# A change to a kernel

A Trainium2 kernel in raw Bass. Each change is traced through the code before it is run; then its result is given, and at the end why.

## The inputs

The reference program's inputs, by name, type and shape:

~~~text
x: float32 [32, 128, 128]
ctx_768: float32 [32, 128, 96]
L0_attn_Wqkv: float32 [128, 384]
L0_attn_bqkv: float32 [384]
L0_attn_Wln: float32 [128, 128]
L0_attn_bln: float32 [128]
L0_xattn_Wq: float32 [128, 128]
L0_xattn_bq: float32 [128]
L0_xattn_Wk: float32 [96, 128]
L0_xattn_bk: float32 [128]
L0_xattn_Wv: float32 [96, 128]
L0_xattn_bv: float32 [128]
L0_xattn_Wo: float32 [128, 128]
L0_xattn_bo: float32 [128]
L0_ffn_router_w: float32 [7, 128]
L0_ffn_routing_bias: float32 [7]
L0_ffn_sw1: float32 [352, 128]
L0_ffn_sw2: float32 [128, 352]
L0_ffn_sw3: float32 [352, 128]
L0_ffn_ew1: float32 [7, 352, 128]
L0_ffn_ew2: float32 [7, 128, 352]
L0_ffn_ew3: float32 [7, 352, 128]
L1_attn_Wq: float32 [128, 128]
L1_attn_Wk: float32 [128, 128]
L1_attn_Wv: float32 [128, 128]
L1_attn_Wo: float32 [128, 128]
L1_xattn_Wq: float32 [128, 128]
L1_xattn_Wk: float32 [96, 128]
L1_xattn_Wv: float32 [96, 128]
L1_xattn_Wo: float32 [128, 128]
L1_ffn_router: float32 [128, 8]
L1_ffn_experts_gate: float32 [8, 128, 64]
L1_ffn_experts_up: float32 [8, 128, 64]
L1_ffn_experts_down: float32 [8, 64, 128]
L1_ffn_shared_gate: float32 [128, 128]
L1_ffn_shared_up: float32 [128, 128]
L1_ffn_shared_down: float32 [128, 128]
~~~

## The kernel

This version passes the check below. Parts that the changes do not touch are left out, as marked.

~~~python
from contextlib import ExitStack
import numpy as np
import concourse.bass as bass
from concourse import mybir
B, N, C, CTX = 32, 128, 128, 96
SEQS = 4
GROUPS = B // SEQS
T = SEQS * N
H, D = 16, 8
NJ, NG = 4, 4
WIN = 64
E0, I0 = 7, 352
E1, I1, S1 = 8, 64, 128
SCALE = D ** -0.5
DVE_STEPS = 49
EPS_LN = 1e-5
EPS_SUM = 1e-7
EPS_NORM2 = 1e-24
MASKED = -1e30
SLOT = 32
CHUNKS0 = [(0, 128), (128, 128), (256, 96)]
def _ranges(parts):
    at, out = 0, {}
    for name, n in parts:
        out[name] = (at, at + n)
        at += n
    return out, at
SPLIT, SPLIT_COLS = _ranges(
    [(f"{a}_{w}", 128) for a in ("X0", "A1", "X1") for w in ("q", "k")]
    + [(f"F0_{w}{e}", I0) for e in range(E0 + 1) for w in ("gate", "up")]
    + [("F1_gate", S1 + E1 * I1), ("F1_up", S1 + E1 * I1)])
PLAIN, PLAIN_COLS = _ranges(
    [("A0_qkv", 3 * C), ("A0_out", C)]
    + [(f"{a}_{w}", n) for a in ("X0", "A1", "X1") for w, n in (("v", C), ("o", NJ * C))]
    + [("F0_router", 8), ("F1_router", 8)]
    + [(f"F0_down{e}", 3 * C) for e in range(E0 + 1)]
    + [("F1_down", 5 * C)])
CONST, CONST_COLS = _ranges(
    [("ident", 128), ("sum", NJ * SLOT), ("spread", NJ * 128), ("first", 8),
     ("A0_bqkv", 3 * C), ("A0_bout", C), ("X0_bv", C), ("X0_bo", C), ("F0_brouter", 8),
     ("X0_bq", 1), ("X0_bk", 1), ("A0_bv", 1), ("one", 1)])
MASK_COLS = 2 * NG * N + N
# ... lines 43 to 47 left out
def counts(rounds):
    return sum(len(c) for c, _ in rounds), sum(len(e) for _, e in rounds)
class Signal:
    def __init__(self, sem, per, base=0):
        self.sem, self.per, self.base = sem, per, base
    def at(self, it, count):
        return it * self.per + self.base + count
def decoder_kernel(nc, x_d, ctx_d, split_d, plain_d, const_d, mask_d, out_d):
    f32, f32r, bf16 = mybir.dt.float32, mybir.dt.float32r, mybir.dt.bfloat16
    ALU = mybir.AluOpType
    ACT = mybir.ActivationFunctionType
    AX = mybir.AxisListType.X
    ctx = ExitStack()
    with ctx:
        def sb(name, shape, dt=f32):
            return ctx.enter_context(nc.sbuf_tensor(name, shape, dt))
        def sig(name, per=1):
            return Signal(ctx.enter_context(nc.semaphore(name)), per)
        shared = {}
        def block_sig(name, own, per):
            if name not in shared:
                shared[name] = [ctx.enter_context(nc.semaphore(name)), 0]
            sem, used = shared[name]
            shared[name][1] += own
            assert used + own <= per
            return Signal(sem, per, used)
# ... lines 74 to 76 left out
        const = sb("const", [128, CONST_COLS])
        masks = sb("masks", [128, MASK_COLS], bf16)
        STAGE = 960
        att_buf = sb("att_buf", [128, 4 * T])
        stage = att_buf[:, 0:2 * STAGE].rearrange("p (i n) -> p i n", i=2)
        big = sb("big", [128, 8 * T])
        half = sb("half", [128, 8])
        wsum = sb("wsum", [128, 4])
        def W(name, rows=128):
            a, b = PLAIN[name]
            return plain[0:rows, a:b]
        def K(name):
            a, b = CONST[name]
            return const[:, a:b]
        ident = K("ident")
# ... lines 92 to 111 left out
        k_lo = sb("k_lo", [128, T], f32r)
        q_stack = sb("q_stack", [128, NG, T], f32r)
        k_stack = sb("k_stack", [128, NG, T], f32r)
        zero_row = sb("zero_row", [4, NG * T])
        v_pad = sb("v_pad", [128, SEQS, H, SLOT])
        row_max = sb("row_max", [128, 2, H])
        maxT = sb("maxT", [H, 2, N], f32r)
        probs = big[:].rearrange("p (i j g n) -> p i j g n", i=2, j=NJ, g=NG)
        num = att_buf[:, 0:2 * T].rearrange("p (i n) -> p i n", i=2)
        rden = sb("rden", [128, 2, N])
        attT = att_buf[:, 2 * T:4 * T].rearrange("p (i j n) -> p i j n", i=2, j=NJ)
        qkv = big[:, 0:3 * T].rearrange("p (b c) -> p b c", b=SEQS)
        sq = big[:, 3 * T:5 * T].rearrange("p (b i c) -> p b i c", b=SEQS, i=2)
        sqn = big[:, 5 * T:7 * T].rearrange("p (b i c) -> p b i c", b=SEQS, i=2)
        sq4 = sb("sq4", [128, SEQS, 2, C])
        ssum = sb("ssum", [128, SEQS, 2])
        rsum = sb("rsum", [128, SEQS, 2])
        qn2 = sb("qn2", [128, SEQS])
# ... lines 130 to 142 left out
        bank = [ctx.enter_context(nc.psum_tensor(f"bank{i}", [128, 512], f32)) for i in range(8)]
        Y = bank[7]
# ... lines 145 to 160 left out
            def __init__(s):
                s.stats = block_sig("ln_stats", 1, 6)
                s.rstd = block_sig("ln_rstd", 1, 6)
                s.x = block_sig("ln_x", 1, 6)
        class Tr:
            def __init__(s, split):
                s.ps = block_sig("xT_ps", 1, 6)
                s.f = block_sig("xT_f", 1, 6)
                if split:
                    s.hi = block_sig("xT_hi", 1, 5)
                    s.lo = block_sig("xT_lo", 1, 5)
        class Att:
            def __init__(s, name, windowed, biased, cross):
# ... lines 174 to 176 left out
                s.k_hi, s.k_lo = block_sig("att_k_hi", 1, 3), block_sig("att_k_lo", 1, 3)
                s.v_sb = block_sig("att_v_sb", 1, 3)
                s.stacked = block_sig("att_stacked", 7 * 16, 3 * 7 * 16)
                s.s_ps = block_sig("att_s_ps", SEQS * NJ, 3 * SEQS * NJ)
                s.max = block_sig("att_max", SEQS * NJ, 3 * SEQS * NJ)
                s.m_ps = block_sig("att_m_ps", SEQS, 3 * SEQS)
                s.m_sb = block_sig("att_m_sb", SEQS, 3 * SEQS)
                s.m_in = [block_sig(f"att_m_in{i}", 16 * SEQS // 2, 3 * 16 * SEQS // 2) for i in range(2)]
                s.t_ps = block_sig("att_t_ps", SEQS * NJ, 3 * SEQS * NJ)
                s.exp = block_sig("att_exp", SEQS * NJ, 3 * SEQS * NJ)
                s.pv = block_sig("att_pv", SEQS, 3 * SEQS)
                s.num = block_sig("att_num", SEQS, 3 * SEQS)
                s.rden = block_sig("att_rden", SEQS, 3 * SEQS)
                s.rden_ps = block_sig("att_rden_ps", SEQS, 3 * SEQS)
                s.att = block_sig("att_att", SEQS, 3 * SEQS)
                s.y = block_sig("att_y", 1, 3)
        class Ffn:
            def __init__(s, name, rounds):
                s.name, s.rounds = name, rounds
                s.chunks, s.experts = counts(rounds)
                chunks, experts = (p + q for p, q in zip(counts(ROUNDS0), counts(ROUNDS1)))
                s.r_ps = block_sig("ffn_r_ps", 1, 2)
                s.r_arg = block_sig("ffn_r_arg", 1, 2)
                s.r_exp = block_sig("ffn_r_exp", 1, 2)
                s.up = block_sig("ffn_up", s.chunks, chunks)
                s.act = block_sig("ffn_act", s.chunks, chunks)
                s.hid = block_sig("ffn_hid", s.chunks, chunks)
                s.down = block_sig("ffn_down", s.experts, experts)
                s.comb = block_sig("ffn_comb", s.experts, experts)
# ... lines 206 to 226 left out
        X0 = Att("x0", False, True, True)
        A1 = Att("a1", True, False, False)
        X1 = Att("x1", False, False, True)
        F0 = Ffn("f0", ROUNDS0)
        F1 = Ffn("f1", ROUNDS1)
        LN = {n: Ln() for n in ("a0", "x0", "f0", "a1", "x1", "f1")}
        TR = {n: Tr(n != "a0") for n in ("a0", "x0", "f0", "a1", "x1", "f1")}
        BEFORE = {"x0": "a0", "f0": "x0", "a1": "f0", "x1": "a1", "f1": "x1"}
# ... lines 235 to 238 left out
        def _(sp):
            def load_x(first):
                sp.dma_start(x_in[:], x_d[bass.ds(first, SEQS)].rearrange("b n c -> n b c")).then_inc(x_loaded.sem, 16)
            def load_c(first):
                sp.dma_start(c_in[:], ctx_d[bass.ds(first, SEQS)].rearrange("b n c -> n b c")).then_inc(c_loaded.sem, 16)
            sp.dma_start(const[:], const_d).then_inc(ld_const.sem, 16)
            sp.dma_start(masks[:], mask_d).then_inc(ld_const.sem, 16)
            sp.dma_start(plain[:], plain_d).then_inc(ld_const.sem, 16)
            for n in range(n_stages):
                if n >= 2:
                    sp.wait_ge(st_lo.sem, n - 1)
                sp.dma_start(stage[:, n % 2, :], split_d[:, n * STAGE:(n + 1) * STAGE]).then_inc(ld_stage[n % 2].sem, 16)
            def attention(s, it):
                sp.wait_ge(s.q_hi.sem, s.q_hi.at(it, 1))
                sp.dma_start(q_stack[0::4].bitcast(f32), q_hi[:].bitcast(f32)).then_inc(s.stacked.sem, 16)
                sp.dma_start(q_stack[1::4].bitcast(f32), q_hi[:].bitcast(f32)).then_inc(s.stacked.sem, 16)
                sp.dma_start(q_stack[3::32].bitcast(f32).rearrange("p g t -> p (g t)"), zero_row[:]).then_inc(s.stacked.sem, 16)
                sp.wait_ge(s.k_hi.sem, s.k_hi.at(it, 1))
                sp.dma_start(k_stack[0::4].bitcast(f32), k_hi[:].bitcast(f32)).then_inc(s.stacked.sem, 16)
                sp.dma_start(k_stack[2::4].bitcast(f32), k_hi[:].bitcast(f32)).then_inc(s.stacked.sem, 16)
                sp.wait_ge(s.q_lo.sem, s.q_lo.at(it, 1))
                sp.dma_start(q_stack[2::4].bitcast(f32), q_lo[:].bitcast(f32)).then_inc(s.stacked.sem, 16)
                sp.wait_ge(s.k_lo.sem, s.k_lo.at(it, 1))
                sp.dma_start(k_stack[1::4].bitcast(f32), k_lo[:].bitcast(f32)).then_inc(s.stacked.sem, 16)
                for b in range(SEQS):
                    sp.wait_ge(s.m_sb.sem, s.m_sb.at(it, b + 1))
                    sp.dma_start(q_stack[3::32, :, b * N:(b + 1) * N].bitcast(f32), maxT[:, b % 2, :].bitcast(f32)).then_inc(s.m_in[b % 2].sem, 16)
            load_x(0)
            load_c(0)
# ... lines 268 to 283 left out
        def _(pe):
            mm = nc.tensor.matmul
            def split_matmul(out, wname, c0, n, hi, lo, rows=128):
                a = SPLIT[wname][0] + c0
                wh, wl = w_hi[0:rows, a:a + n], w_lo[0:rows, a:a + n]
                mm(out, wh, lo[:], start=True, stop=False)
                mm(out, wl, hi[:], start=False, stop=False)
                return mm(out, wh, hi[:], start=False, stop=True)
            def transpose_x(s, src):
                for b in range(SEQS):
                    last = nc.tensor.transpose(bank[6][:, b * N:(b + 1) * N], src[:, b, :], ident)
                last.then_inc(s.ps.sem, 1)
# ... lines 296 to 320 left out
            def attention(s, t, it):
# ... lines 322 to 327 left out
                if s.name == "x0":
                    pe.wait_ge(cT_l.sem, cT_l.at(it, 1))
                split_matmul(bank[1][:], name + "_k", 0, 128, kv_hi, kv_lo, rows).then_inc(s.k_ps.sem, 1)
                pe.wait_ge(t.f.sem, t.f.at(it, 1))
                for b in range(SEQS):
                    last = mm(bank[2][:, b * C:(b + 1) * C], kv_f[:, b * N:(b + 1) * N], W(name + "_v", rows), start=True, stop=True)
                last.then_inc(s.v_ps.sem, 1)
                def scores(b):
                    for j in range(NJ):
                        u = b * NJ + j
                        if u == 0:
                            pe.wait_ge(s.stacked.sem, s.stacked.at(it, 7 * 16))
                        if u >= 2:
                            pe.wait_ge(s.max.sem, s.max.at(it, u - 1))
                        p = bank[u % 2]
                        if s.windowed:
                            mm(p[:], masks[:, 2 * NG * N:], masks[:, 0:NG * N], start=True, stop=False)
                        for g in range(NG):
                            last = mm(p[:, g * N:(g + 1) * N], q_stack[SLOT * j:SLOT * (j + 1), g, b * N:(b + 1) * N],
                                      k_stack[SLOT * j:SLOT * (j + 1), g, b * N:(b + 1) * N],
                                      start=not s.windowed, stop=not s.windowed or g == NG - 1)
                        last.then_inc(s.s_ps.sem, 1)
                def transpose_max(b):
                    pe.wait_ge(s.max.sem, s.max.at(it, NJ * (b + 1)))
                    if b >= 1:
                        pe.wait_ge(s.m_sb.sem, s.m_sb.at(it, b))
                    nc.tensor.transpose(bank[6][0:H, 0:N], row_max[:, b % 2, :], ident).then_inc(s.m_ps.sem, 1)
                def scores_T(b):
                    pe.wait_ge(s.m_in[b % 2].sem, s.m_in[b % 2].at(it, 16 * (b // 2 + 1)))
                    for j in range(NJ):
                        u = b * NJ + j
                        if u == 0:
                            pe.wait_ge(s.v_sb.sem, s.v_sb.at(it, 1))
                        if u >= 2:
                            pe.wait_ge(s.exp.sem, s.exp.at(it, u - 1))
                        p = bank[2 + u % 2]
                        if s.windowed:
                            mm(p[:], masks[:, 2 * NG * N:], masks[:, NG * N:2 * NG * N], start=True, stop=False)
                        for g in range(NG):
                            last = mm(p[:, g * N:(g + 1) * N], k_stack[SLOT * j:SLOT * (j + 1), g, b * N:(b + 1) * N],
                                      q_stack[SLOT * j:SLOT * (j + 1), g, b * N:(b + 1) * N],
                                      start=not s.windowed, stop=not s.windowed or g == NG - 1)
                        last.then_inc(s.t_ps.sem, 1)
                def probs_v(b):
                    pe.wait_ge(s.exp.sem, s.exp.at(it, NJ * (b + 1)))
                    if b >= 1:
                        pe.wait_ge(s.num.sem, s.num.at(it, b))
                        pe.wait_ge(s.rden.sem, s.rden.at(it, b))
                        pe.wait_ge(s.att.sem, s.att.at(it, b))
                    a = CONST["sum"][0]
                    for j in range(NJ):
                        for g in range(NG):
                            mm(bank[4][SLOT * g:SLOT * (g + 1), j * N:(j + 1) * N], v_pad[:, b, 4 * j + g, :], probs[:, b % 2, j, g, :], start=True, stop=True)
                    for j in range(NJ):
                        for g in range(NG):
                            last = mm(bank[5][SLOT * g:SLOT * (g + 1), 0:N], const[:, a + SLOT * j:a + SLOT * (j + 1)], probs[:, b % 2, j, g, :],
                                      start=j == 0, stop=j == NJ - 1, skip_group_check=True)
                    last.then_inc(s.pv.sem, 1)
                def spread_and_project(b):
                    pe.wait_ge(s.rden.sem, s.rden.at(it, b + 1))
                    a = CONST["spread"][0]
                    for j in range(NJ):
                        last = mm(bank[5][:, j * N:(j + 1) * N], const[:, a + 128 * j:a + 128 * (j + 1)], rden[:, b % 2, :], start=True, stop=True)
                    last.then_inc(s.rden_ps.sem, 1)
                def project(b):
                    pe.wait_ge(s.att.sem, s.att.at(it, b + 1))
                    wo = W(name + "_o")
                    for j in range(NJ):
                        last = mm(Y[:, b * C:(b + 1) * C], attT[:, b % 2, j, :], wo[:, j * C:(j + 1) * C], start=j == 0, stop=j == NJ - 1)
                    if b == SEQS - 1:
                        last.then_inc(s.y.sem, 1)
                for step in range(SEQS + 3):
                    if step < SEQS:
                        scores(step)
                    if 0 <= step - 3:
                        project(step - 3)
                    if 0 <= step - 1 < SEQS:
                        scores_T(step - 1)
                    if step < SEQS:
                        transpose_max(step)
                    if 0 <= step - 2 < SEQS:
                        probs_v(step - 2)
                        spread_and_project(step - 2)
            def swiglu(s, t, it):
                name = s.name.upper()
                pe.wait_ge(t.f.sem, t.f.at(it, 1))
                for b in range(SEQS):
                    last = mm(bank[6][:, b * 8:(b + 1) * 8], xT[:, b * N:(b + 1) * N], W(name + "_router"), start=True, stop=True)
                last.then_inc(s.r_ps.sem, 1)
                pe.wait_ge(t.hi.sem, t.hi.at(it, 1))
                pe.wait_ge(t.lo.sem, t.lo.at(it, 1))
                state = {"u": 0, "e": 0}
                def up(r):
                    for c0, n in s.rounds[r][0]:
                        u = state["u"]
                        wg, wu = (f"F0_gate{r}", f"F0_up{r}") if name == "F0" else ("F1_gate", "F1_up")
                        if u >= 2:
                            pe.wait_ge(s.act.sem, s.act.at(it, u - 1))
                        split_matmul(bank[u % 2][0:n, :], wg, c0, n, xT_hi, xT_lo)
                        if u >= 2:
                            pe.wait_ge(s.hid.sem, s.hid.at(it, u - 1))
                        split_matmul(bank[2 + u % 2][0:n, :], wu, c0, n, xT_hi, xT_lo).then_inc(s.up.sem, 1)
                        state["u"] += 1
                def down(r):
                    done = sum(len(c) for c, _ in s.rounds[:r + 1])
                    pe.wait_ge(s.hid.sem, s.hid.at(it, done))
                    for e, pieces in s.rounds[r][1]:
                        k = state["e"]
                        if k >= 2:
                            pe.wait_ge(s.comb.sem, s.comb.at(it, k - 1))
                        wd = W(f"F0_down{r}" if name == "F0" else "F1_down")
                        for b in range(SEQS):
                            for i, (slot, r0, n, col) in enumerate(pieces):
                                last = mm(bank[4 + k % 2][:, b * C:(b + 1) * C], hidden[r0:r0 + n, r % 2, slot, b * N:(b + 1) * N],
                                          wd[r0:r0 + n, col:col + C], start=i == 0, stop=i == len(pieces) - 1)
                        last.then_inc(s.down.sem, 1)
                        state["e"] += 1
                for r in range(len(s.rounds) + 1):
                    if r < len(s.rounds):
                        up(r)
                    if r >= 1:
                        down(r - 1)
# ... lines 450 to 468 left out
        def _(sc):
            act_fn = nc.scalar.activation
            def copy_xT(t, it, split):
                sc.wait_ge(t.ps.sem, t.ps.at(it, 1))
                if split:
                    act_fn(xT_hi[:], bank[6][:], ACT.Copy).then_inc(t.hi.sem, 1)
                    sc.wait_ge(t.lo.sem, t.lo.at(it, 1))
                act_fn(xT[:], bank[6][:], ACT.Copy).then_inc(t.f.sem, 1)
            def linear_attention(it):
                for b in range(SEQS):
                    sc.wait_ge(a0_qkv.sem, a0_qkv.at(it, b + 1))
                    for i in range(2):
                        last = act_fn(sq[:, b, i, :], qkv[:, b, i * C:(i + 1) * C], ACT.Square, accum_out=ssum[:, b, i:i + 1])
                last.then_inc(a0_sq.sem, 1)
                sc.wait_ge(a0_sqn.sem, a0_sqn.at(it, 1))
                act_fn(sq4[:, :, 1, :], sqn[:, :, 1, :], ACT.Square).then_inc(a0_sq4k.sem, 1)
                for b in range(SEQS):
                    last = act_fn(sq4[:, b, 0, :], sqn[:, b, 0, :], ACT.Square, accum_out=qn2[:, b:b + 1])
                last.then_inc(a0_sq4q.sem, 1)
                sc.wait_ge(a0_q2T_ps.sem, a0_q2T_ps.at(it, 1))
                act_fn(q2T[:], bank[6][:], ACT.Copy).then_inc(a0_q2T.sem, 1)
                sc.wait_ge(a0_u_ps.sem, a0_u_ps.at(it, 1))
                act_fn(uT[:], bank[0][:], ACT.Identity, bias=K("A0_bv")).then_inc(a0_u.sem, 1)
            def attention(s, it):
                bias_q = K("X0_bq") if s.biased else 0.0
                bias_k = K("X0_bk") if s.biased else 0.0
                sc.wait_ge(s.q_ps.sem, s.q_ps.at(it, 1))
                act_fn(q_hi[:], bank[0][:], ACT.Identity, bias=bias_q).then_inc(s.q_hi.sem, 1)
                sc.wait_ge(s.k_ps.sem, s.k_ps.at(it, 1))
                act_fn(k_hi[:], bank[1][:], ACT.Identity, bias=bias_k).then_inc(s.k_hi.sem, 1)
                def max_out(b):
                    sc.wait_ge(s.m_ps.sem, s.m_ps.at(it, b + 1))
                    if b >= 2:
                        sc.wait_ge(s.m_in[b % 2].sem, s.m_in[b % 2].at(it, 16 * (b // 2)))
                    act_fn(maxT[:, b % 2, :], bank[6][0:H, 0:N], ACT.Copy).then_inc(s.m_sb.sem, 1)
                def exps(b):
                    if b >= 2:
                        sc.wait_ge(s.pv.sem, s.pv.at(it, b - 1))
                    for j in range(NJ):
                        u = b * NJ + j
                        sc.wait_ge(s.t_ps.sem, s.t_ps.at(it, u + 1))
                        act_fn(probs[:, b % 2, j].rearrange("p g n -> p (g n)"), bank[2 + u % 2][:], ACT.Exp, scale=SCALE).then_inc(s.exp.sem, 1)
                def num_out(b):
                    sc.wait_ge(s.pv.sem, s.pv.at(it, b + 1))
                    act_fn(num[:, b % 2, :], bank[4][:], ACT.Copy).then_inc(s.num.sem, 1)
                for step in range(SEQS + 3):
                    if 0 <= step - 1 < SEQS:
                        exps(step - 1)
                    if step < SEQS:
                        max_out(step)
                    if 0 <= step - 2 < SEQS:
                        num_out(step - 2)
            def swiglu(s, it):
                sc.wait_ge(s.r_arg.sem, s.r_arg.at(it, 1))
                act_fn(rt[1][:], rt[0][:], ACT.Exp, scale=-1.0 if s.name == "f0" else 1.0).then_inc(s.r_exp.sem, 1)
                u = 0
                for chunks, _ in s.rounds:
                    for _, n in chunks:
                        sc.wait_ge(s.up.sem, s.up.at(it, u + 1))
                        if u >= 2:
                            sc.wait_ge(s.hid.sem, s.hid.at(it, u - 1))
                        act_fn(act[0:n, u % 2, :], bank[u % 2][0:n, :], ACT.Silu).then_inc(s.act.sem, 1)
                        u += 1
            sc.wait_ge(ld_const.sem, 48)
            with sc.Fori(0, GROUPS) as it:
                copy_xT(TR["a0"], it, False)
                sc.wait_ge(cT_ps.sem, cT_ps.at(it, 1))
                act_fn(cT_hi[:], bank[7][0:CTX, :], ACT.Copy).then_inc(cT_h.sem, 1)
                sc.wait_ge(cT_l.sem, cT_l.at(it, 1))
                act_fn(cT[:], bank[7][0:CTX, :], ACT.Copy).then_inc(cT_f.sem, 1)
                linear_attention(it)
                copy_xT(TR["x0"], it, True)
# ... lines 541 to 550 left out
        def _(po):
            po.memset(zero_row[:], 0.0)
            po.memset(v_pad[:], 0.0)
            po.memset(q_stack[:].bitcast(f32), 0.0)
            po.memset(k_stack[:].bitcast(f32), -1.0)
            po.memset(half[:], -0.5)
            po.memset(coef[:], 1.0).then_inc(fills.sem, 1)
            def rstd_of(l, it):
                po.wait_ge(l.stats.sem, l.stats.at(it, 1))
                po.tensor_tensor(rstd[:], var[:], half[:, 0:SEQS], ALU.pow).then_inc(l.rstd.sem, 1)
            def with_bias(done, src, name, it):
                bias = K(name).unsqueeze(1).to_broadcast((128, SEQS, C))
                po.tensor_tensor(xb[:], src[:], bias, ALU.add).then_inc(done.sem, 1)
            po.wait_ge(ld_const.sem, 48)
            with po.Fori(0, GROUPS) as it:
                po.wait_ge(x_loaded.sem, x_loaded.at(it, 16))
                with_bias(a0_xb, x_in, "A0_bout", it)
                po.wait_ge(a0_qn.sem, a0_qn.at(it, 1))
                po.tensor_tensor(qr[:], qn2c[:], half[:, 0:SEQS], ALU.pow).then_inc(a0_qr.sem, 1)
                po.wait_ge(a0_kn.sem, a0_kn.at(it, 1))
                po.tensor_tensor(kr[:], kn2c[:], half[:, 0:SEQS], ALU.pow).then_inc(a0_kr.sem, 1)
                rstd_of(LN["a0"], it)
                po.wait_ge(LN["a0"].x.sem, LN["a0"].x.at(it, 1))
                with_bias(x0_xb, x, "X0_bo", it)
                for n in ("x0", "f0", "a1", "x1", "f1"):
                    rstd_of(LN[n], it)
        @block.vector
        def _(dv):
            tt, ts, stt = nc.vector.tensor_tensor, nc.vector.tensor_scalar, nc.vector.scalar_tensor_tensor
            steps = [0]
            def then(ins, it):
                steps[0] += 1
                ins.then_inc(dve_step.sem, 1)
                dv.wait_ge(dve_step.sem, dve_step.at(it, steps[0]))
            def layernorm(l, it, to=x):
                for b in range(SEQS):
                    last = nc.vector.bn_stats(bn[:, b, :], z[:, b, :])
# ... lines 588 to 597 left out
            def split_xT(t, it):
                dv.wait_ge(t.hi.sem, t.hi.at(it, 1))
                tt(xT_lo[:], bank[6][:], xT_hi[:].bitcast(f32), ALU.subtract).then_inc(t.lo.sem, 1)
            def flat(a):
                return a[:].rearrange("p b c -> p (b c)")
            def linear_attention(it):
                bias = K("A0_bqkv")
                for b in range(SEQS):
                    dv.wait_ge(a0_ps.sem, a0_ps.at(it, b + 1))
                    tt(qkv[:, b, :], bank[b][:, 0:3 * C], bias, ALU.add).then_inc(a0_qkv.sem, 1)
                dv.wait_ge(a0_sq.sem, a0_sq.at(it, 1))
                then(ts(rsum[:], ssum[:], EPS_SUM, None, ALU.add), it)
                then(nc.vector.reciprocal(rsum[:], rsum[:]), it)
                tt(sqn.rearrange("p b i c -> p (b i) c"), sq.rearrange("p b i c -> p (b i) c"),
                   rsum[:].rearrange("p b i -> p (b i)").unsqueeze(2).to_broadcast((128, SEQS * 2, C)), ALU.mult).then_inc(a0_sqn.sem, 1)
                dv.wait_ge(a0_sq4q.sem, a0_sq4q.at(it, 1))
                ts(qn2c[:], qn2[:], EPS_NORM2, None, ALU.max).then_inc(a0_qn.sem, 1)
                dv.wait_ge(a0_kn_ps.sem, a0_kn_ps.at(it, 1))
                ts(kn2c[:], bank[4][:, 0:SEQS], EPS_NORM2, None, ALU.max).then_inc(a0_kn.sem, 1)
                dv.wait_ge(a0_qr.sem, a0_qr.at(it, 1))
                tt(q2[:], sqn[:, :, 0, :], qr[:].unsqueeze(2).to_broadcast((128, SEQS, C)), ALU.mult).then_inc(a0_q2.sem, 1)
                dv.wait_ge(a0_kr.sem, a0_kr.at(it, 1))
                dv.wait_ge(a0_kv_ps.sem, a0_kv_ps.at(it, 1))
# ... lines 621 to 626 left out
            def attention(s, it):
                dv.wait_ge(s.q_hi.sem, s.q_hi.at(it, 1))
                bq = K("X0_bq") if s.biased else 0.0
                bk = K("X0_bk") if s.biased else 0.0
                stt(q_lo[:], bank[0][:], bq, q_hi[:].bitcast(f32), ALU.add, ALU.subtract).then_inc(s.q_lo.sem, 1)
                dv.wait_ge(s.k_hi.sem, s.k_hi.at(it, 1))
                stt(k_lo[:], bank[1][:], bk, k_hi[:].bitcast(f32), ALU.add, ALU.subtract).then_inc(s.k_lo.sem, 1)
                dv.wait_ge(s.v_ps.sem, s.v_ps.at(it, 1))
                for b in range(SEQS):
                    src = bank[2][:, b * C:(b + 1) * C].rearrange("p (h d) -> p h d", d=D)
                    if s.biased:
                        last = tt(v_pad[:, b, :, 0:D], src, K("X0_bv").rearrange("p (h d) -> p h d", d=D), ALU.add)
                    else:
                        last = nc.vector.tensor_copy(v_pad[:, b, :, 0:D], src)
                last.then_inc(s.v_sb.sem, 1)
                def maxima(b):
                    if b >= 2:
                        dv.wait_ge(s.m_ps.sem, s.m_ps.at(it, b - 1))
                    for j in range(NJ):
                        u = b * NJ + j
                        dv.wait_ge(s.s_ps.sem, s.s_ps.at(it, u + 1))
                        nc.vector.tensor_reduce(row_max[:, b % 2, NG * j:NG * (j + 1)],
                                                bank[u % 2][:].rearrange("p (g k) -> p g k", g=NG), AX, ALU.max).then_inc(s.max.sem, 1)
                def normalise(b):
                    dv.wait_ge(s.pv.sem, s.pv.at(it, b + 1))
                    nc.vector.reciprocal(rden[:, b % 2, :], bank[5][:, 0:N]).then_inc(s.rden.sem, 1)
                    dv.wait_ge(s.rden_ps.sem, s.rden_ps.at(it, b + 1))
                    dv.wait_ge(s.num.sem, s.num.at(it, b + 1))
                    tt(attT[:, b % 2].rearrange("p j n -> p (j n)"), bank[5][:], num[:, b % 2, :], ALU.mult).then_inc(s.att.sem, 1)
                for step in range(SEQS + 2):
                    if step < SEQS:
                        maxima(step)
                    if 0 <= step - 2:
                        normalise(step - 2)
                if s.biased:
                    dv.wait_ge(x0_xb.sem, x0_xb.at(it, 1))
                dv.wait_ge(s.y.sem, s.y.at(it, 1))
                then(tt(flat(z), Y[:], flat(xb if s.biased else x), ALU.add), it)
            def first_of_max(p, n, mx, onehot, it):
                first = K("first")[:, 0:n].unsqueeze(1).to_broadcast((128, SEQS, n))
                then(nc.vector.tensor_reduce(mx[:], p, AX, ALU.max), it)
                then(tt(onehot, p, mx[:].unsqueeze(2).to_broadcast((128, SEQS, n)), ALU.is_equal), it)
                then(tt(onehot, onehot, first, ALU.mult), it)
                then(nc.vector.tensor_reduce(rs[3][:], onehot, AX, ALU.max), it)
                then(tt(onehot, rs[3][:].unsqueeze(2).to_broadcast((128, SEQS, n)), first, ALU.is_equal), it)
            def route0(s, it):
# ... lines 673 to 675 left out
                then(tt(logits, bank[6][:, 0:SEQS * 8].rearrange("p (b e) -> p b e", e=8),
                        K("F0_brouter").unsqueeze(1).to_broadcast((128, SEQS, 8)), ALU.add), it)
                ts(logits, logits, -50.0, 50.0, ALU.max, ALU.min).then_inc(s.r_arg.sem, 1)
                dv.wait_ge(s.r_exp.sem, s.r_exp.at(it, 1))
                then(ts(rt[2][:], rt[1][:], 1.0, None, ALU.add), it)
# ... lines 681 to 706 left out
            def swiglu(s, it):
                (route0 if s.name == "f0" else route1)(s, it)
                u = e = 0
                for r in range(len(s.rounds) + 1):
                    if r < len(s.rounds):
                        for slot, (_, n) in enumerate(s.rounds[r][0]):
                            dv.wait_ge(s.act.sem, s.act.at(it, u + 1))
                            if r >= 2:
                                dv.wait_ge(s.down.sem, s.down.at(it, sum(len(x[1]) for x in s.rounds[:r - 1])))
                            tt(hidden[0:n, r % 2, slot, :], bank[2 + u % 2][0:n, :], act[0:n, u % 2, :], ALU.mult).then_inc(s.hid.sem, 1)
                            u += 1
                    if r >= 1:
                        for _ in s.rounds[r - 1][1]:
                            dv.wait_ge(s.down.sem, s.down.at(it, e + 1))
                            if e:
                                dv.wait_ge(s.comb.sem, s.comb.at(it, e))
                            for b in range(SEQS):
                                last = stt(z[:, b, :], bank[4 + e % 2][:, b * C:(b + 1) * C], coef[:, b, e:e + 1],
                                           (z if e else x)[:, b, :], ALU.mult, ALU.add)
                            last.then_inc(s.comb.sem, 1)
                            e += 1
                dv.wait_ge(s.comb.sem, s.comb.at(it, s.experts))
# ... lines 729 to 747 left out
            with dv.Fori(0, GROUPS) as it:
                dv.wait_ge(cT_h.sem, cT_h.at(it, 1))
                tt(cT_lo[:], bank[7][0:CTX, :], cT_hi[:].bitcast(f32), ALU.subtract).then_inc(cT_l.sem, 1)
                linear_attention(it)
                layernorm(LN["a0"], it)
# ... lines 753 to 767 left out
            assert steps[0] == DVE_STEPS, steps[0]
def _packed(parts, table, cols, rows=128):
    out = np.zeros((rows, cols), np.float32)
    for name, a in parts.items():
        c0, _ = table[name]
        out[:a.shape[0], c0:c0 + a.shape[1]] = a
    return out
def _slots(w):
    return w.reshape(w.shape[0], NJ, NG, D).transpose(0, 1, 3, 2).reshape(w.shape[0], C)
def _out_rows(w):
    out = np.zeros((NG, SLOT, NJ, C), w.dtype)
    out[:, :D] = w.reshape(NJ, NG, D, C).transpose(1, 2, 0, 3)
    return out.reshape(128, NJ * C)
def _chunk_rows(w):
    out = np.zeros((128, 3 * C), w.dtype)
    for i, (r0, n) in enumerate(CHUNKS0):
        out[:n, i * C:(i + 1) * C] = w[r0:r0 + n]
    return out
def _rows(v):
    return np.broadcast_to(v[None, :], (128, v.shape[0]))
def _layout(a):
# ... lines 789 to 805 left out
        split[f"F0_up{e + 1}"] = a["L0_ffn_ew3"][e].T
        plain[f"F0_down{e + 1}"] = _chunk_rows(a["L0_ffn_ew2"][e].T)
    sums = np.zeros((128, NJ, SLOT), np.float32)
    spread = np.zeros((NG, SLOT, NJ, NG, SLOT), np.float32)
    for j in range(NJ):
        sums[:, j, j::NJ] = 1
        for g in range(NG):
            spread[g, j, j, g, :] = 1
    bqkv = a["L0_attn_bqkv"]
    const = {
        "ident": np.eye(128, dtype=np.float32), "sum": sums.reshape(128, -1), "spread": spread.reshape(128, -1),
        "first": _rows(np.arange(8, 0, -1).astype(np.float32)),
        "A0_bqkv": _rows(bqkv), "A0_bout": _rows(a["L0_attn_bln"]), "X0_bv": _rows(a["L0_xattn_bv"]),
        "X0_bo": _rows(a["L0_xattn_bo"]), "F0_brouter": _rows(a["L0_ffn_routing_bias"]),
# ... lines 820 to 824 left out
    masks = np.concatenate([np.tile(mask, (1, NG)), np.tile(mask.T, (1, NG)), np.eye(N)], 1)
    return (_packed(split, SPLIT, SPLIT_COLS), _packed(plain, PLAIN, PLAIN_COLS),
            _packed(const, CONST, CONST_COLS), masks)
def kernel(**inputs):
# ... lines 829 to 833 left out
    split, plain, const, masks = _layout(a)
# ... lines 835 to 838 left out
    args = [nc.dram_tensor(f"in_{n}", v.shape, _mybir.dt.from_np(v.dtype), kind="ExternalInput").ap() for n, v in arrays.items()]
    out = nc.dram_tensor("out_x", (B, N, C), _mybir.dt.float32, kind="ExternalOutput").ap()
# ... lines 841 to 844 left out
~~~

## The check

Each version is built for the chip and then run in the instruction-level simulator with its race detector on. The run must end, and the outputs must be finite and agree with the reference within bounds. A version can fail by a data race, a semaphore race, a deadlock, NaN or inf, wrong values, a read of memory that it has not written, or a refusal by the build. The simulator fills memory that was never written with NaN and refuses most reads of bytes that still belong to an earlier tile.

## Change 1, to the kernel above

~~~diff
--- before.py
+++ after.py
@@ -31,12 +31,12 @@
     + [("F1_gate", S1 + E1 * I1), ("F1_up", S1 + E1 * I1)])
 PLAIN, PLAIN_COLS = _ranges(
     [("A0_qkv", 3 * C), ("A0_out", C)]
-    + [(f"{a}_{w}", n) for a in ("X0", "A1", "X1") for w, n in (("v", C), ("o", NJ * C))]
+    + [(f"{a}_{w}", C) for a in ("X0", "A1", "X1") for w in ("v", "o")]
     + [("F0_router", 8), ("F1_router", 8)]
     + [(f"F0_down{e}", 3 * C) for e in range(E0 + 1)]
     + [("F1_down", 5 * C)])
 CONST, CONST_COLS = _ranges(
-    [("ident", 128), ("sum", NJ * SLOT), ("spread", NJ * 128), ("first", 8),
+    [("ident", 128), ("sum", NJ * SLOT), ("first", 8),
      ("A0_bqkv", 3 * C), ("A0_bout", C), ("X0_bv", C), ("X0_bo", C), ("F0_brouter", 8),
      ("X0_bq", 1), ("X0_bk", 1), ("A0_bv", 1), ("one", 1)])
 MASK_COLS = 2 * NG * N + N
@@ -77,8 +77,6 @@
         const = sb("const", [128, CONST_COLS])
         masks = sb("masks", [128, MASK_COLS], bf16)
         STAGE = 960
-        att_buf = sb("att_buf", [128, 4 * T])
-        stage = att_buf[:, 0:2 * STAGE].rearrange("p (i n) -> p i n", i=2)
         big = sb("big", [128, 8 * T])
         half = sb("half", [128, 8])
         wsum = sb("wsum", [128, 4])
@@ -112,18 +110,20 @@
         k_lo = sb("k_lo", [128, T], f32r)
         q_stack = sb("q_stack", [128, NG, T], f32r)
         k_stack = sb("k_stack", [128, NG, T], f32r)
-        zero_row = sb("zero_row", [4, NG * T])
+        q_diag = sb("q_diag", [128, 2, NG, NJ, N], f32r)
+        k_diag = sb("k_diag", [128, 2, NG, NJ, N], f32r)
+        zero_row = sb("zero_row", [NJ, T])
         v_pad = sb("v_pad", [128, SEQS, H, SLOT])
         row_max = sb("row_max", [128, 2, H])
         maxT = sb("maxT", [H, 2, N], f32r)
-        probs = big[:].rearrange("p (i j g n) -> p i j g n", i=2, j=NJ, g=NG)
-        num = att_buf[:, 0:2 * T].rearrange("p (i n) -> p i n", i=2)
+        stage = big[:, 0:2 * STAGE].rearrange("p (i n) -> p i n", i=2)
+        probs = big[:].rearrange("p (i g j n) -> p i g j n", i=2, j=NJ, g=NG)
         rden = sb("rden", [128, 2, N])
-        attT = att_buf[:, 2 * T:4 * T].rearrange("p (i j n) -> p i j n", i=2, j=NJ)
+        attT = sb("attT", [128, 2, N])
         qkv = big[:, 0:3 * T].rearrange("p (b c) -> p b c", b=SEQS)
         sq = big[:, 3 * T:5 * T].rearrange("p (b i c) -> p b i c", b=SEQS, i=2)
         sqn = big[:, 5 * T:7 * T].rearrange("p (b i c) -> p b i c", b=SEQS, i=2)
-        sq4 = sb("sq4", [128, SEQS, 2, C])
+        sq4 = sq
         ssum = sb("ssum", [128, SEQS, 2])
         rsum = sb("rsum", [128, SEQS, 2])
         qn2 = sb("qn2", [128, SEQS])
@@ -177,6 +177,8 @@
                 s.k_hi, s.k_lo = block_sig("att_k_hi", 1, 3), block_sig("att_k_lo", 1, 3)
                 s.v_sb = block_sig("att_v_sb", 1, 3)
                 s.stacked = block_sig("att_stacked", 7 * 16, 3 * 7 * 16)
+                s.k_diag = block_sig("att_k_diag", SEQS, 3 * SEQS)
+                s.q_diag = block_sig("att_q_diag", SEQS, 3 * SEQS)
                 s.s_ps = block_sig("att_s_ps", SEQS * NJ, 3 * SEQS * NJ)
                 s.max = block_sig("att_max", SEQS * NJ, 3 * SEQS * NJ)
                 s.m_ps = block_sig("att_m_ps", SEQS, 3 * SEQS)
@@ -185,9 +187,7 @@
                 s.t_ps = block_sig("att_t_ps", SEQS * NJ, 3 * SEQS * NJ)
                 s.exp = block_sig("att_exp", SEQS * NJ, 3 * SEQS * NJ)
                 s.pv = block_sig("att_pv", SEQS, 3 * SEQS)
-                s.num = block_sig("att_num", SEQS, 3 * SEQS)
                 s.rden = block_sig("att_rden", SEQS, 3 * SEQS)
-                s.rden_ps = block_sig("att_rden_ps", SEQS, 3 * SEQS)
                 s.att = block_sig("att_att", SEQS, 3 * SEQS)
                 s.y = block_sig("att_y", 1, 3)
         class Ffn:
@@ -252,7 +252,7 @@
                 sp.wait_ge(s.q_hi.sem, s.q_hi.at(it, 1))
                 sp.dma_start(q_stack[0::4].bitcast(f32), q_hi[:].bitcast(f32)).then_inc(s.stacked.sem, 16)
                 sp.dma_start(q_stack[1::4].bitcast(f32), q_hi[:].bitcast(f32)).then_inc(s.stacked.sem, 16)
-                sp.dma_start(q_stack[3::32].bitcast(f32).rearrange("p g t -> p (g t)"), zero_row[:]).then_inc(s.stacked.sem, 16)
+                sp.dma_start(q_stack[3::32].bitcast(f32), zero_row[:].unsqueeze(1).to_broadcast((NJ, NG, T))).then_inc(s.stacked.sem, 16)
                 sp.wait_ge(s.k_hi.sem, s.k_hi.at(it, 1))
                 sp.dma_start(k_stack[0::4].bitcast(f32), k_hi[:].bitcast(f32)).then_inc(s.stacked.sem, 16)
                 sp.dma_start(k_stack[2::4].bitcast(f32), k_hi[:].bitcast(f32)).then_inc(s.stacked.sem, 16)
@@ -333,29 +333,25 @@
                     last = mm(bank[2][:, b * C:(b + 1) * C], kv_f[:, b * N:(b + 1) * N], W(name + "_v", rows), start=True, stop=True)
                 last.then_inc(s.v_ps.sem, 1)
                 def scores(b):
-                    for j in range(NJ):
-                        u = b * NJ + j
-                        if u == 0:
-                            pe.wait_ge(s.stacked.sem, s.stacked.at(it, 7 * 16))
+                    pe.wait_ge(s.k_diag.sem, s.k_diag.at(it, b + 1))
+                    for g in range(NG):
+                        u = b * NG + g
                         if u >= 2:
                             pe.wait_ge(s.max.sem, s.max.at(it, u - 1))
                         p = bank[u % 2]
                         if s.windowed:
                             mm(p[:], masks[:, 2 * NG * N:], masks[:, 0:NG * N], start=True, stop=False)
-                        for g in range(NG):
-                            last = mm(p[:, g * N:(g + 1) * N], q_stack[SLOT * j:SLOT * (j + 1), g, b * N:(b + 1) * N],
-                                      k_stack[SLOT * j:SLOT * (j + 1), g, b * N:(b + 1) * N],
-                                      start=not s.windowed, stop=not s.windowed or g == NG - 1)
-                        last.then_inc(s.s_ps.sem, 1)
+                        mm(p[:], q_stack[:, g, b * N:(b + 1) * N], k_diag[:, b % 2, g].rearrange("p j n -> p (j n)"),
+                           start=not s.windowed, stop=True).then_inc(s.s_ps.sem, 1)
                 def transpose_max(b):
-                    pe.wait_ge(s.max.sem, s.max.at(it, NJ * (b + 1)))
+                    pe.wait_ge(s.max.sem, s.max.at(it, NG * (b + 1)))
                     if b >= 1:
                         pe.wait_ge(s.m_sb.sem, s.m_sb.at(it, b))
                     nc.tensor.transpose(bank[6][0:H, 0:N], row_max[:, b % 2, :], ident).then_inc(s.m_ps.sem, 1)
                 def scores_T(b):
-                    pe.wait_ge(s.m_in[b % 2].sem, s.m_in[b % 2].at(it, 16 * (b // 2 + 1)))
-                    for j in range(NJ):
-                        u = b * NJ + j
+                    pe.wait_ge(s.q_diag.sem, s.q_diag.at(it, b + 1))
+                    for g in range(NG):
+                        u = b * NG + g
                         if u == 0:
                             pe.wait_ge(s.v_sb.sem, s.v_sb.at(it, 1))
                         if u >= 2:
@@ -363,51 +359,38 @@
                         p = bank[2 + u % 2]
                         if s.windowed:
                             mm(p[:], masks[:, 2 * NG * N:], masks[:, NG * N:2 * NG * N], start=True, stop=False)
-                        for g in range(NG):
-                            last = mm(p[:, g * N:(g + 1) * N], k_stack[SLOT * j:SLOT * (j + 1), g, b * N:(b + 1) * N],
-                                      q_stack[SLOT * j:SLOT * (j + 1), g, b * N:(b + 1) * N],
-                                      start=not s.windowed, stop=not s.windowed or g == NG - 1)
-                        last.then_inc(s.t_ps.sem, 1)
+                        mm(p[:], k_stack[:, g, b * N:(b + 1) * N], q_diag[:, b % 2, g].rearrange("p j n -> p (j n)"),
+                           start=not s.windowed, stop=True).then_inc(s.t_ps.sem, 1)
                 def probs_v(b):
-                    pe.wait_ge(s.exp.sem, s.exp.at(it, NJ * (b + 1)))
+                    pe.wait_ge(s.exp.sem, s.exp.at(it, NG * (b + 1)))
                     if b >= 1:
-                        pe.wait_ge(s.num.sem, s.num.at(it, b))
-                        pe.wait_ge(s.rden.sem, s.rden.at(it, b))
                         pe.wait_ge(s.att.sem, s.att.at(it, b))
                     a = CONST["sum"][0]
                     for j in range(NJ):
                         for g in range(NG):
-                            mm(bank[4][SLOT * g:SLOT * (g + 1), j * N:(j + 1) * N], v_pad[:, b, 4 * j + g, :], probs[:, b % 2, j, g, :], start=True, stop=True)
+                            mm(bank[5][SLOT * g:SLOT * (g + 1), 0:N], const[:, a + SLOT * j:a + SLOT * (j + 1)], probs[:, b % 2, g, j, :],
+                               start=j == 0, stop=j == NJ - 1, skip_group_check=True)
                     for j in range(NJ):
                         for g in range(NG):
-                            last = mm(bank[5][SLOT * g:SLOT * (g + 1), 0:N], const[:, a + SLOT * j:a + SLOT * (j + 1)], probs[:, b % 2, j, g, :],
+                            last = mm(bank[4][SLOT * g:SLOT * (g + 1), 0:N], v_pad[:, b, 4 * j + g, :], probs[:, b % 2, g, j, :],
                                       start=j == 0, stop=j == NJ - 1, skip_group_check=True)
                     last.then_inc(s.pv.sem, 1)
-                def spread_and_project(b):
-                    pe.wait_ge(s.rden.sem, s.rden.at(it, b + 1))
-                    a = CONST["spread"][0]
-                    for j in range(NJ):
-                        last = mm(bank[5][:, j * N:(j + 1) * N], const[:, a + 128 * j:a + 128 * (j + 1)], rden[:, b % 2, :], start=True, stop=True)
-                    last.then_inc(s.rden_ps.sem, 1)
                 def project(b):
                     pe.wait_ge(s.att.sem, s.att.at(it, b + 1))
-                    wo = W(name + "_o")
-                    for j in range(NJ):
-                        last = mm(Y[:, b * C:(b + 1) * C], attT[:, b % 2, j, :], wo[:, j * C:(j + 1) * C], start=j == 0, stop=j == NJ - 1)
+                    last = mm(Y[:, b * C:(b + 1) * C], attT[:, b % 2, :], W(name + "_o"), start=True, stop=True)
                     if b == SEQS - 1:
                         last.then_inc(s.y.sem, 1)
-                for step in range(SEQS + 3):
+                for step in range(SEQS + 4):
                     if step < SEQS:
                         scores(step)
-                    if 0 <= step - 3:
-                        project(step - 3)
-                    if 0 <= step - 1 < SEQS:
-                        scores_T(step - 1)
+                    if 0 <= step - 4:
+                        project(step - 4)
+                    if 0 <= step - 2 < SEQS:
+                        scores_T(step - 2)
+                    if 0 <= step - 3 < SEQS:
+                        probs_v(step - 3)
                     if step < SEQS:
                         transpose_max(step)
-                    if 0 <= step - 2 < SEQS:
-                        probs_v(step - 2)
-                        spread_and_project(step - 2)
             def swiglu(s, t, it):
                 name = s.name.upper()
                 pe.wait_ge(t.f.sem, t.f.at(it, 1))
@@ -501,23 +484,28 @@
                     if b >= 2:
                         sc.wait_ge(s.m_in[b % 2].sem, s.m_in[b % 2].at(it, 16 * (b // 2)))
                     act_fn(maxT[:, b % 2, :], bank[6][0:H, 0:N], ACT.Copy).then_inc(s.m_sb.sem, 1)
+                def diagonal(b):
+                    sc.wait_ge(s.m_in[b % 2].sem, s.m_in[b % 2].at(it, 16 * (b // 2 + 1)))
+                    if b >= 2:
+                        sc.wait_ge(s.t_ps.sem, s.t_ps.at(it, NG * (b - 1)))
+                    for j in range(NJ):
+                        rows = slice(SLOT * j, SLOT * (j + 1))
+                        last = act_fn(q_diag[rows, b % 2, :, j, :], q_stack[rows, :, b * N:(b + 1) * N].bitcast(f32), ACT.Copy)
+                    last.then_inc(s.q_diag.sem, 1)
                 def exps(b):
                     if b >= 2:
                         sc.wait_ge(s.pv.sem, s.pv.at(it, b - 1))
-                    for j in range(NJ):
-                        u = b * NJ + j
+                    for g in range(NG):
+                        u = b * NG + g
                         sc.wait_ge(s.t_ps.sem, s.t_ps.at(it, u + 1))
-                        act_fn(probs[:, b % 2, j].rearrange("p g n -> p (g n)"), bank[2 + u % 2][:], ACT.Exp, scale=SCALE).then_inc(s.exp.sem, 1)
-                def num_out(b):
-                    sc.wait_ge(s.pv.sem, s.pv.at(it, b + 1))
-                    act_fn(num[:, b % 2, :], bank[4][:], ACT.Copy).then_inc(s.num.sem, 1)
-                for step in range(SEQS + 3):
+                        act_fn(probs[:, b % 2, g].rearrange("p j n -> p (j n)"), bank[2 + u % 2][:], ACT.Exp, scale=SCALE).then_inc(s.exp.sem, 1)
+                for step in range(SEQS + 2):
                     if 0 <= step - 1 < SEQS:
-                        exps(step - 1)
+                        diagonal(step - 1)
                     if step < SEQS:
                         max_out(step)
                     if 0 <= step - 2 < SEQS:
-                        num_out(step - 2)
+                        exps(step - 2)
             def swiglu(s, it):
                 sc.wait_ge(s.r_arg.sem, s.r_arg.at(it, 1))
                 act_fn(rt[1][:], rt[0][:], ACT.Exp, scale=-1.0 if s.name == "f0" else 1.0).then_inc(s.r_exp.sem, 1)
@@ -553,6 +541,8 @@
             po.memset(v_pad[:], 0.0)
             po.memset(q_stack[:].bitcast(f32), 0.0)
             po.memset(k_stack[:].bitcast(f32), -1.0)
+            po.memset(q_diag[:].bitcast(f32), 0.0)
+            po.memset(k_diag[:].bitcast(f32), 0.0)
             po.memset(half[:], -0.5)
             po.memset(coef[:], 1.0).then_inc(fills.sem, 1)
             def rstd_of(l, it):
@@ -632,32 +622,45 @@
                 dv.wait_ge(s.k_hi.sem, s.k_hi.at(it, 1))
                 stt(k_lo[:], bank[1][:], bk, k_hi[:].bitcast(f32), ALU.add, ALU.subtract).then_inc(s.k_lo.sem, 1)
                 dv.wait_ge(s.v_ps.sem, s.v_ps.at(it, 1))
-                for b in range(SEQS):
-                    src = bank[2][:, b * C:(b + 1) * C].rearrange("p (h d) -> p h d", d=D)
+                for j in range(NJ):
+                    to = v_pad[:, :, NG * j:NG * (j + 1), D * j:D * (j + 1)]
+                    src = bank[2][:].rearrange("p (b j g d) -> p b j g d", b=SEQS, j=NJ, g=NG)[:, :, j]
                     if s.biased:
-                        last = tt(v_pad[:, b, :, 0:D], src, K("X0_bv").rearrange("p (h d) -> p h d", d=D), ALU.add)
+                        bv = K("X0_bv").rearrange("p (j g d) -> p j g d", j=NJ, g=NG)[:, j].unsqueeze(1)
+                        last = tt(to, src, bv.to_broadcast((128, SEQS, NG, D)), ALU.add)
                     else:
-                        last = nc.vector.tensor_copy(v_pad[:, b, :, 0:D], src)
+                        last = nc.vector.tensor_copy(to, src)
                 last.then_inc(s.v_sb.sem, 1)
+                dv.wait_ge(s.stacked.sem, s.stacked.at(it, 7 * 16))
+                def diagonal(b):
+                    if b >= 2:
+                        dv.wait_ge(s.s_ps.sem, s.s_ps.at(it, NG * (b - 1)))
+                    for j in range(NJ):
+                        rows = slice(SLOT * j, SLOT * (j + 1))
+                        last = nc.vector.tensor_copy(k_diag[rows, b % 2, :, j, :], k_stack[rows, :, b * N:(b + 1) * N].bitcast(f32))
+                    last.then_inc(s.k_diag.sem, 1)
                 def maxima(b):
                     if b >= 2:
                         dv.wait_ge(s.m_ps.sem, s.m_ps.at(it, b - 1))
-                    for j in range(NJ):
-                        u = b * NJ + j
+                    for g in range(NG):
+                        u = b * NG + g
                         dv.wait_ge(s.s_ps.sem, s.s_ps.at(it, u + 1))
-                        nc.vector.tensor_reduce(row_max[:, b % 2, NG * j:NG * (j + 1)],
-                                                bank[u % 2][:].rearrange("p (g k) -> p g k", g=NG), AX, ALU.max).then_inc(s.max.sem, 1)
+                        nc.vector.tensor_reduce(row_max[:, b % 2, g::NG],
+                                                bank[u % 2][:].rearrange("p (j k) -> p j k", j=NJ), AX, ALU.max).then_inc(s.max.sem, 1)
                 def normalise(b):
                     dv.wait_ge(s.pv.sem, s.pv.at(it, b + 1))
                     nc.vector.reciprocal(rden[:, b % 2, :], bank[5][:, 0:N]).then_inc(s.rden.sem, 1)
-                    dv.wait_ge(s.rden_ps.sem, s.rden_ps.at(it, b + 1))
-                    dv.wait_ge(s.num.sem, s.num.at(it, b + 1))
-                    tt(attT[:, b % 2].rearrange("p j n -> p (j n)"), bank[5][:], num[:, b % 2, :], ALU.mult).then_inc(s.att.sem, 1)
-                for step in range(SEQS + 2):
+                    dv.wait_ge(s.rden.sem, s.rden.at(it, b + 1))
+                    tt(attT[:, b % 2, :], bank[4][:, 0:N], rden[:, b % 2, :], ALU.mult).then_inc(s.att.sem, 1)
+                diagonal(0)
+                diagonal(1)
+                for step in range(SEQS + 3):
                     if step < SEQS:
                         maxima(step)
-                    if 0 <= step - 2:
-                        normalise(step - 2)
+                    if 2 <= step + 2 < SEQS:
+                        diagonal(step + 2)
+                    if 0 <= step - 3:
+                        normalise(step - 3)
                 if s.biased:
                     dv.wait_ge(x0_xb.sem, x0_xb.at(it, 1))
                 dv.wait_ge(s.y.sem, s.y.at(it, 1))
@@ -775,9 +778,7 @@
 def _slots(w):
     return w.reshape(w.shape[0], NJ, NG, D).transpose(0, 1, 3, 2).reshape(w.shape[0], C)
 def _out_rows(w):
-    out = np.zeros((NG, SLOT, NJ, C), w.dtype)
-    out[:, :D] = w.reshape(NJ, NG, D, C).transpose(1, 2, 0, 3)
-    return out.reshape(128, NJ * C)
+    return w.reshape(NJ, NG, D, C).transpose(1, 0, 2, 3).reshape(C, C)
 def _chunk_rows(w):
     out = np.zeros((128, 3 * C), w.dtype)
     for i, (r0, n) in enumerate(CHUNKS0):
@@ -806,14 +807,11 @@
         split[f"F0_up{e + 1}"] = a["L0_ffn_ew3"][e].T
         plain[f"F0_down{e + 1}"] = _chunk_rows(a["L0_ffn_ew2"][e].T)
     sums = np.zeros((128, NJ, SLOT), np.float32)
-    spread = np.zeros((NG, SLOT, NJ, NG, SLOT), np.float32)
     for j in range(NJ):
-        sums[:, j, j::NJ] = 1
-        for g in range(NG):
-            spread[g, j, j, g, :] = 1
+        sums[:, j, D * j:D * (j + 1)] = 1
     bqkv = a["L0_attn_bqkv"]
     const = {
-        "ident": np.eye(128, dtype=np.float32), "sum": sums.reshape(128, -1), "spread": spread.reshape(128, -1),
+        "ident": np.eye(128, dtype=np.float32), "sum": sums.reshape(128, -1),
         "first": _rows(np.arange(8, 0, -1).astype(np.float32)),
         "A0_bqkv": _rows(bqkv), "A0_bout": _rows(a["L0_attn_bln"]), "X0_bv": _rows(a["L0_xattn_bv"]),
         "X0_bo": _rows(a["L0_xattn_bo"]), "F0_brouter": _rows(a["L0_ffn_routing_bias"]),
~~~

### Trace

**1. Hunks, in order.**
- `PLAIN`/`CONST`: each `_o` shrinks from 512 to 128 columns, and `spread` goes.
- Buffers: `att_buf` and `num` go, and `stage` becomes a view of `big`. `q_diag` and `k_diag` are added, `zero_row` becomes [4, 512], `probs` is reordered (g, j), `attT` becomes [128, 2, 128], and `sq4 = sq`.
- Signals: `k_diag` and `q_diag` are added; `num` and `rden_ps` go.
- SP: the zero-row DMA uses a broadcast source.
- PE: `scores` and `scores_T` loop over g with one 512-column matmul each. `probs_v` accumulates over j in banks 4 and 5, `spread_and_project` goes, `project` is one matmul, and the step schedule changes.
- ACT: `diagonal` is added, `num_out` goes, and the order inside a step changes.
- Pool: two memsets are added.
- DVE: block-offset `v_pad` fill, `diagonal`, strided `row_max`, shorter `normalise`, one more step.
- Host: `_out_rows` and `sums`.

**2. Space.** Added: two diag tiles of 2·4·4·128·4 = 16384 B, plus `attT` at 1024. Removed: `att_buf` 8192, `zero_row` 6144, `sq4` 4096, `spread` 2048, and 1152 columns of `plain` (4608 if fp32). The net is about +8.5 KiB. Several tile declarations are left out, so the total cannot be formed.

**3. `stage` inside `big`.** Could the first `qkv` write hit staged weights still being read? The printed starts of the ACT and Pool programs go straight to `Fori` with no read of `stage`, and SP waits on `st_lo`. The splitting lines are left out; a DVE prologue before `dv.Fori`, with a wait that covers those reads, would put them ahead of `qkv`. Nothing printed contradicts that.

**4. `sq4 = sq`.** ACT overwrites `sq` only after `sc.wait_ge(a0_sqn.sem, ...)`, and `a0_sqn` is incremented by the DVE multiply that reads `sq`. The source `sqn` lies at 5T..7T and `sq` at 3T..5T, so they are disjoint. Closed by that wait.

**5. Arithmetic of the block-diagonal form.** `k_diag[rows, b % 2, :, j, :]` holds slot j's rows only, and Pool's memset zeroes the rest. A 128-row contraction therefore gives head 4j+g in column block j. `row_max[:, b % 2, g::NG]` puts it at 4j+g, the order in which `maxT` is scattered to `q_stack[3::32]`. Values go to `v_pad` columns 8j..8j+7, so bank 4 row 32g+8j+d holds one head. `sums` places denominators on the same rows of bank 5, and `_out_rows` transposes to (g, j, d). The values agree.

**6. PSUM accumulation.** The j-outer loops open four groups per bank, one for each g at partitions 32g. The Trainium skill's PSUM page gives a start flag the reach of one bank and the quadrants written, so groups in different quadrants are independent. No group clears another.

**7. New operands and waits.** The diag copies use 32-partition slices at 0, 32, 64 and 96 with one tensor input. The `v_pad` patterns have three free dimensions. PE lost its wait on `stacked`, but DVE now has `dv.wait_ge(s.stacked.sem, s.stacked.at(it, 7 * 16))` before `diagonal(0)`, and PE waits `k_diag`. Likewise `q_diag` follows ACT's wait on `m_in`. Reuse of a `k_diag` half waits `s_ps` at NG·(b−1), all units through b−2; `q_diag` does the same with `t_ps`. These orders hold. Whether every engine waits `fills` is left out.

**8. Can the new step orders proceed? First the DVE side.** DVE runs diagonal 0 and 1, maxima(0), diagonal(2), maxima(1), diagonal(3), maxima(2), and so on. `diagonal(2)` needs `s_ps` 4, from `scores(0)`; `scores(2)` needs `k_diag` 3. With PE issuing `scores(0)`, `transpose_max(0)`, `scores(1)`, that closes without a cycle.

**9. PE and ACT, steps 0 and 1, block x0, it = 0 (base 0).**
- PE: `scores(0)`, `transpose_max(0)` (`m_ps` = 1), `scores(1)`, then `transpose_max(1)` after `m_sb` 1 (`m_ps` = 2).
- ACT: `max_out(0)` (`m_sb` = 1), SP's DMA fills `m_in[0]` to 16, `diagonal(0)` (`q_diag` = 1), `max_out(1)` (`m_sb` = 2).

All of these are met.

**10. Step 2 on both engines.**
- PE order: `scores(2)`, `scores_T(0)`, then `transpose_max(2)`; `project` and `probs_v` have not begun.
- ACT order: `diagonal(1)`, `max_out(2)`, then `exps(0)`.

`scores_T(0)` passes `q_diag` 1. Units u = 0 and 1 fill banks 2 and 3, giving `t_ps` = 2. At u = 2 the unchanged line `pe.wait_ge(s.exp.sem, s.exp.at(it, u - 1))` asks for `exp` ≥ 1.

Who gives the first `exp`? Only `exps(0)`, which on ACT's queue sits behind `max_out(2)`. That begins with `sc.wait_ge(s.m_ps.sem, s.m_ps.at(it, b + 1))`, which asks for `m_ps` ≥ 3 while its value is 2.

The third `m_ps` comes only from `transpose_max(2)`, which PE issues after `scores_T(0)`. PE waits for ACT, and ACT waits for PE.

**11. Does anything break that circle?** The waits sit in each engine's own instruction stream, and the Trainium skill's PE reordering moves only weight loads, not a matmul past a wait. No other engine increments `att_exp` or `att_m_ps`. In the code before, ACT ran `exps(step - 1)` ahead of `max_out(step)`, so `exps(0)` did not depend on `transpose_max(2)` there. The circle stands on every schedule.

**12. Remaining places.** `normalise` waits `rden` before its multiply, and `project(b)` waits `att`. `probs_v(b)` waits `att` b before rewriting banks 4 and 5. Nothing earlier than the stall appears.

**13. Weighing.** The one certain fault is the cycle in step 2 of the first cross-attention: PE at `exp` ≥ 1, ACT at `m_ps` ≥ 3. It does not depend on timing. A build refusal over space remains possible because the total is not visible. The forecast is a deadlock.

Verdict before the run: it deadlocks (chance of passing: 2 in 100).

### Result

The version deadlocked.

~~~text
DeadlockException: Deadlock detected!
simulate(): machine quiescent with 11 timeline(s) still parked — deadlock:
  Core 0: PE waits for ACT, ACT waits for PE.
  The program has branches, so an instruction said to be still to come may never run.
  Core 0: PE is stuck at I-366 (Matmult, kernel.py:362): att_exp (Sem155) is 0 and must be >= 1. ACT I-1774 (Activation, kernel.py:501) would add 1, but comes 3 instructions after I-1767, where ACT is stuck; 47 more instructions would add to it.
  Core 0: ACT is stuck at I-1767 (EventSemaphore, just before kernel.py:486): att_m_ps (Sem150) is 2 and must be >= 3. PE I-317 (Matmult, kernel.py:350) adds 1 on each pass of its loop, and PE is stuck in that loop at I-366; 11 more instructions would add to it.
  Core 0: DVE is stuck at I-2579 (TensorReduce, kernel.py:648): att_s_ps (Sem148) is 12 and must be >= 13. PE I-302 (Matmult, kernel.py:344) adds 1 on each pass of its loop, and PE is stuck in that loop at I-366; 47 more instructions would add to it.
  Core 0: PL is stuck at I-2314 (TensorTensor, kernel.py:550): ln_stats (Sem168) is 1 and must be >= 2. DVE I-2466 (TensorScalarPtr, kernel.py:583)
~~~

## Trying a fix

Step 10 found this fault: PE at `att_exp` >= 1 is `scores_T(0)` at u = 2, and ACT at `att_m_ps` >= 3 is `max_out(2)`, queued ahead of `exps(0)`. The repair must put `exps(step - 2)` before `max_out(step)`, as the earlier ACT order did.

~~~diff
--- before.py
+++ after.py
@@ -503,8 +503,8 @@
                     if 0 <= step - 1 < SEQS:
                         diagonal(step - 1)
+                    if 0 <= step - 2 < SEQS:
+                        exps(step - 2)
                     if step < SEQS:
                         max_out(step)
-                    if 0 <= step - 2 < SEQS:
-                        exps(step - 2)
             def swiglu(s, it):
                 sc.wait_ge(s.r_arg.sem, s.r_arg.at(it, 1))
~~~

In step 2 ACT now supplies `exp` 1 to 4 while PE runs `scores_T(0)`, and PE then reaches `transpose_max(2)`. In later steps `diagonal` needs only an earlier `max_out`, `exps(b)` needs `pv` b - 1 from a previous step, and `project` waits for `att`, which DVE's `normalise` gives after the `pv` of `probs_v` in the step before. No count or space changes. The remaining risk is a race or a wrong value that the stall hid in later blocks; the traced reuse waits make that unlikely. Chance of passing: 88 in 100.

The patched version passed the check.

The run confirms that the swap ends the deadlock, with no race or wrong value found by the simulator; no chip ran it. It cures the fault and keeps the whole change. It gives up only `max_out(step)` running ahead of `exps(step - 2)`.

The cause's "must put" is too strong: by the code, moving `transpose_max(step)` ahead of `scores_T(step - 2)` on PE also breaks the circle, untested. The forecast's "`diagonal` needs only an earlier `max_out`" is false: it waits `m_in`, filled by SP's DMA, and from b = 2 also `t_ps`.

## Why change 1 failed

The rule comes from the waits in the code and the message: an instruction that supplies a count never runs if it is queued behind a wait that itself needs an instruction queued behind the wait for that count. Before the change, `exps(step - 1)` preceded `max_out(step)` on ACT.

A chip run (not run) would hang too: the Trainium skill's hang page names unsatisfiable sets of semaphore waits as a cause, and both waits sit in their engines' own streams.

The trace in hindsight. The forecast was right. Step 10 decided it, and its counts hold. Step 11 correctly names the order that protected the code before.

Step 3 is false where it says the programs "go straight to `Fori`": Pool first runs eight memsets, and both engines wait `ld_const` at 48; none of these reads `stage`.

Step 3 also guessed at a DVE prologue, and step 7 left the `fills` wait open, both on left-out lines. The run settles the space doubt of steps 2 and 13, since the program was built. The patched version's pass shows that the checker found no fault there from the `stage` overlay or the `fills` order.

To carry over. When a change shifts pipeline stages on one or more engines that wait on each other, write the order of each of these engines for each step, from the first in which a moved stage runs. Check that no wait needs an instruction queued behind a wait that itself depends, directly or through other engines, on something queued behind the first wait.
